# A change to a kernel

A Trainium2 kernel in raw Bass. Each change is traced through the code before it is run; then its result is given, and at the end why.

## The inputs

From the reference program:

~~~python
kernel_name = 'mk_xattn_ffn_d1_seqx_r4_8a6e81'
~~~

The reference program's inputs, by name, type and shape:

~~~text
x: float32 [16, 256, 256]
ctx_768: float32 [16, 77, 192]
L0_xattn_Wq: float32 [256, 512]
L0_xattn_Wk: float32 [192, 512]
L0_xattn_Wv: float32 [192, 512]
L0_xattn_Wo: float32 [512, 256]
L0_xattn_bo: float32 [256]
L0_ffn_wqkv: float32 [2, 256, 1536]
L0_ffn_q_scale: float32 [2, 64]
L0_ffn_k_scale: float32 [2, 64]
L0_ffn_wo: float32 [2, 512, 256]
L0_ffn_ln_g: float32 [2, 256]
L0_ffn_ln_b: float32 [2, 256]
L0_ffn_w1: float32 [2, 256, 1364]
L0_ffn_b1: float32 [2, 1364]
L0_ffn_w2: float32 [2, 682, 256]
L0_ffn_b2: float32 [2, 256]
~~~

## The kernel

This version passes the check below. Parts that the changes do not touch are left out, as marked.

~~~python
from contextlib import ExitStack
import numpy as np
import concourse.bass as bass
from concourse import mybir
F32 = mybir.dt.float32
F32R = mybir.dt.float32r
ALU = mybir.AluOpType
ACT = mybir.ActivationFunctionType
AX = mybir.AxisListType
P = 128
SEQS, T, D = 16, 256, 256
NT = T // P
KC = D // P
HEADS, DH = 8, 64
INNER = HEADS * DH
IC = INNER // P
CTX, CD = 77, 192
LAYERS = 2
ITEMS = LAYERS * SEQS
HID = int(D * 4 * 2 / 3)
FC = -(-HID // P)
TAIL = HID - (FC - 1) * P
TAIL_G = 64
W1C = 2 * (FC - 1) + 1
QKV = 3 * INNER
# ... lines 26 to 33 left out
WEIGHT = {name: n + 1 for n, name in enumerate(
    ["xq", "xo", "wo0", "w20", "qkv0", "w10", "qkv1", "wo1", "w11", "w21"])}
def rope_tables():
# ... lines 37 to 40 left out
    scale = (base[None, :] ** power[:, None]).astype(np.float32)
# ... lines 42 to 54 left out
def at(n, per, k):
    if isinstance(n, int):
        return n * per + k
    i, c = n
    return i * (2 * per) + (c * per + k)
def of_parity(n):
    return 16 * (n // 2 + 1) if isinstance(n, int) else n[0] * 16 + 16 * (n[1] // 2 + 1)
def plus(n, d):
    return n + d if isinstance(n, int) else (n[0], n[1] + d)
# ... lines 64 to 67 left out
def build(nc, x, ctx_in, xwq, xwk, xwv, xwo, xbo, wqkv, qsc, ksc, wo, lng, lnb, w1, b1, w2, b2, rope, mask, ident, out):
    ctx = ExitStack()
    with ctx:
        def sb(name, shape, dt=F32, where=ctx):
            return where.enter_context(nc.sbuf_tensor(name, shape, dt))
        def sem(name):
            return ctx.enter_context(nc.semaphore(name))
        y_dram = nc.dram_tensor("y_state", (SEQS, P, NT, D), F32, kind="Internal").ap()
        x1_dram = nc.dram_tensor("x1_state", (SEQS, P, NT, D), F32, kind="Internal").ap()
        pb = ctx.enter_context(nc.psum_tensor("pb", [P, 8, 512], F32))
# ... lines 78 to 85 left out
        b1_t = sb("b1_t", [P, LAYERS, 2, FC])
        lng_t = sb("lng_t", [P, LAYERS, KC])
        lnb_t = sb("lnb_t", [P, LAYERS, KC])
# ... lines 89 to 92 left out
        w1_hi = sb("w1_hi", [P, KC, W1C, P], F32R)
        w1_lo = sb("w1_lo", [P, KC, W1C, P], F32R)
        w2_hi = sb("w2_hi", [P, FC, D], F32R)
        w2_lo = sb("w2_lo", [P, FC, D], F32R)
        raw_a = sb("raw_a", [P, KC * QKV])
# ... lines 98 to 132 left out
        L = ctx.enter_context(ExitStack())
# ... lines 134 to 153 left out
        h_n = sb("h_n", [P, NT, D], where=L)
        h_hi = sb("h_hi", [P, KC, T], F32R, L)
        h_lo = sb("h_lo", [P, KC, T], F32R, L)
# ... lines 157 to 162 left out
        x_cur = sb("x_cur", [P, NT, D], where=L)
# ... lines 164 to 167 left out
        id_in, const_in = sem("id_in"), sem("const_in")
        raw_a_in, raw_b_in = sem("raw_a_in"), sem("raw_b_in")
        w_hi, w_lo = sem("w_hi"), sem("w_lo")
        const_made = sem("const_made")
        zero_made = sem("zero_made")
        x_load, c_load = [sem(f"x_load{u}") for u in range(2)], [sem(f"c_load{u}") for u in range(2)]
        x_bst, x_bmv = sem("x_bst"), sem("x_bmv")
        x_eps, x_rst = sem("x_eps"), sem("x_rst")
        x_norm = sem("x_norm")
        x_bias = sem("x_bias")
        x_tr, c_tr = sem("x_tr"), sem("c_tr")
        x_thi, x_tlo = sem("x_thi"), sem("x_tlo")
        c_cp = sem("c_cp")
        x_pq, x_pk, x_pv = sem("x_pq"), sem("x_pk"), sem("x_pv")
        x_cq, x_ck, x_cv = sem("x_cq"), sem("x_ck"), sem("x_cv")
        x_s, x_max, x_exp, x_rec, x_pn = sem("x_s"), sem("x_max"), sem("x_exp"), sem("x_rec"), sem("x_pn")
        x_ptr, x_ptc, x_av = sem("x_ptr"), sem("x_ptc"), sem("x_av")
        x_ohi, x_olo, x_wo = sem("x_ohi"), sem("x_olo"), sem("x_wo")
        x_res1, y_bst, y_bmv, y_eps, y_rst, y_norm = [sem(n) for n in (
            "x_res1", "y_bst", "y_bmv", "y_eps", "y_rst", "y_norm")]
        x1_store, y_store = sem("x1_store"), sem("y_store")
        stats_seen, scores_seen = sem("stats_seen"), sem("scores_seen")
        cur_load, res_load, orig_load, x2_store = [sem(n) for n in (
            "cur_load", "res_load", "orig_load", "x2_store")]
        pe_down, dve_down = sem("pe_down"), sem("dve_down")
        pe_xt, act_xhi, dve_xlo = sem("pe_xt"), sem("act_xhi"), sem("dve_xlo")
        pe_qkv, act_sq, act_v = sem("pe_qkv"), sem("act_sq"), sem("act_v")
        dve_ss, dve_cl, dve_rope = sem("dve_ss"), sem("dve_cl"), sem("dve_rope")
        pool_inv, pool_sum, pool_qk = sem("pool_inv"), sem("pool_sum"), sem("pool_qk")
        pe_qkt, act_qkt = sem("pe_qkt"), sem("act_qkt")
        pe_s, dve_max, act_exp, dve_rec, dve_pn = sem("pe_s"), sem("dve_max"), sem("act_exp"), sem("dve_rec"), sem("dve_pn")
# ... lines 199 to 205 stand in the diff
        x_rows = x.rearrange("s (t p) d -> s p t d", p=P)
        out_rows = out.rearrange("s (t p) d -> s p t d", p=P)
        def one(t, n):
            return t[bass.ds(n, 1)].rearrange("o p t d -> p (o t) d")
# ... lines 210 to 217 left out
        def x_roles(g):
            whole = isinstance(g, int)
            a = None if whole and g >= SEQS else g
            b = None if whole and not 1 <= g <= SEQS else plus(g, -1)
            d = None if whole and g < 2 else plus(g, -2)
            return a, b, d, (g if whole else g[1]) % 2
# ... lines 224 to 236 left out
        def l_roles(g):
            a = g if not isinstance(g, int) or g < ITEMS else None
            b = plus(g, -1) if not isinstance(g, int) or 1 <= g <= ITEMS else None
            c = plus(g, -2) if not isinstance(g, int) or 2 <= g <= ITEMS + 1 else None
            d = plus(g, -3) if not isinstance(g, int) or g >= 3 else None
            return a, b, c, d, (g if isinstance(g, int) else g[1]) % 2
        def has_next(a):
            return a is not None and not (isinstance(a, int) and a == ITEMS - 1)
        QKV_PLACE = {(0, 0): 1, (0, 1): 2, (0, 2): 3, (1, 0): 4, (1, 2): 5, (1, 1): 6}
        W1_BANK = [4, 0, 1, 2, 4, 0]
        S_BANK = [3, 4, 3, 4, 3, 4]
        PT_BANK = [5, 7, 5, 7, 5, 2]
        QT_BANK = [5, 4, 1, 2]
        def heads_of(u):
            return range(u // 2 * 4 + u % 2, u // 2 * 4 + 4, 2) if u < 4 else range(u % 2, HEADS, 2)
        def layer_of(n, layer):
            return n // SEQS if isinstance(n, int) else layer
        def seq_of(n, layer):
            return n % SEQS if isinstance(n, int) else n[0] * 2 + (n[1] - layer * SEQS)
# ... lines 256 to 262 stand in the diff
            nonlocal CONSTS
            def load_x(n):
                par = (n if isinstance(n, int) else n[1]) % 2
                sp.dma_start(x_in[:, par], one(x_rows, index(n))).then_inc(x_load[par], 16)
                sp.dma_start(c_in[0:CTX, par, 0:CD],
                             ctx_in[bass.ds(index(n), 1)].rearrange("o s d -> s (o d)")).then_inc(c_load[par], 16)
            sp.wait_ge(zero_made, 1)
            load_x(0)
            sp.dma_start(ones_at[:], ident).then_inc(id_in, 16)
            sp.dma_start(raw_a[:, 0:KC * INNER].rearrange("p (c n) -> p c n", c=KC),
                         xwq.rearrange("(c p) n -> p c n", p=P)).then_inc(raw_a_in, 16)
            sp.dma_start(raw_a[:, KC * INNER:KC * INNER + IC * D].rearrange("p (c n) -> p c n", c=IC),
                         xwo.rearrange("(c p) n -> p c n", p=P)).then_inc(raw_a_in, 16)
# ... lines 276 to 283 left out
            for layer in range(LAYERS):
                consts.append((b2_t[:, layer], b2[layer].partition_broadcast(P)))
                consts.append((b1_t[:, layer], b1[layer]))
                consts.append((lng_t[:, layer], lng[layer]))
                consts.append((lnb_t[:, layer], lnb[layer]))
# ... lines 289 to 293 left out
            for dst, src in consts:
                sp.dma_start(dst, src).then_inc(const_in, 16)
            CONSTS = 16 * len(consts)
# ... lines 297 to 304 left out
            def load_w1(layer):
                sp.dma_start(raw_a[:, 0:KC * W1C * P].rearrange("p (c n) -> p c n", c=KC),
                             w1[layer].rearrange("(c p) n -> p c n", p=P)).then_inc(raw_a_in, 16)
            load_b(0)
            def run_x(g):
                a, b, d, par = x_roles(g)
                if d is not None:
                    sp.wait_ge(x_res1, at(d, 1, 1))
                    sp.dma_start(one(x1_dram, index(d)), x1_x[:]).then_inc(x1_store, 16)
                    sp.wait_ge(y_norm, at(d, 1, 1))
                    sp.dma_start(one(y_dram, index(d)), y_x[:]).then_inc(y_store, 16)
                if not isinstance(g, int) or g < SEQS - 2:
                    sp.wait_ge(x_norm, at(a, 1, 1))
                    sp.wait_ge(x_bias, at(a, 1, 1))
                    sp.wait_ge(c_tr, at(a, 1, 1))
                    load_x(plus(a, 2))
                if isinstance(g, int) and g == 0:
                    sp.wait_ge(w_lo, WEIGHT["xo"])
                    load_qkv(0)
                if isinstance(g, int) and g == 1:
                    sp.wait_ge(w_lo, WEIGHT["qkv0"])
                    load_w1(0)
                    load_b(1)
                if isinstance(g, int) and g == SEQS - 1:
                    sp.wait_ge(y_store, 16 * (SEQS - 2))
                    sp.dma_start(x_cur[:], one(y_dram, 0)).then_inc(cur_load, 16)
                    sp.dma_start(x_res[:], one(y_dram, 0)).then_inc(res_load, 16)
                    sp.wait_ge(w_lo, WEIGHT["w10"])
# ... lines 333 to 335 left out
            with sp.Fori(1, SEQS // 2 - 2) as i:
                for u in range(2):
                    run_x((i, u + 1))
            for g in range(SEQS - 3, SEQS + 2):
                run_x(g)
            sp.wait_ge(x1_store, 16 * SEQS)
# ... lines 342 to 347 stand in the diff
                        sp.dma_start(x_res[:], one(y_dram, seq_of(b, layer))).then_inc(res_load, 16)
                if d is not None:
                    if layer_of(d, layer) == LAYERS - 1:
                        sp.wait_ge(dve_out, at(plus(d, -SEQS), 1, 1))
                        dst = out_rows
                    else:
                        sp.wait_ge(dve_x2, at(d, 1, 1))
                        dst = y_dram
# ... lines 356 to 364 stand in the diff
                    load_w1(1)
            l_iterations(sp, run_l, between)
            sp.wait_ge(x2_store, 16 * ITEMS)
        @block.tensor
        def _(pe):
            def bank(b):
                return pb[:, b]
            def split_product(dst, pairs):
                for n, (s_hi, s_lo, m_hi, m_lo) in enumerate(pairs):
                    for k, (s, m) in enumerate(((s_hi, m_hi), (s_hi, m_lo), (s_lo, m_hi))):
                        mm = pe.matmul(dst, s, m, start=(n == 0 and k == 0),
                                       stop=(n == len(pairs) - 1 and k == 2))
                return mm
            def turn_x(n):
                pe.wait_ge(cur_load, at(n, 16, 16))
                for c in range(KC):
                    for t in range(NT):
# ... lines 382 to 387 stand in the diff
                    for t in range(NT):
                        mm = pe.transpose(pb[:, 0, c * T + t * P:c * T + t * P + P], xn[:, t, c * P:c * P + P], id_f)
                mm.then_inc(x_tr, 1)
                pe.wait_ge(c_load[par], of_parity(a))
                for c in range(2):
                    mm = pe.transpose(pb[:, 1, c * P:c * P + CTX], c_in[0:CTX, par, c * P:c * P + P],
                                      id_f[0:CTX, 0:CTX])
                mm.then_inc(c_tr, 1)
            def x_scores(b, par, t):
# ... lines 397 to 401 left out
                for k in range(4):
                    for odd in range(2):
                        r = odd * DH
                        mm = pe.matmul(pb[:, 2 + odd, k * P:k * P + CTX], xq_t[r:r + DH, par, k, t * P:t * P + P],
                                       xk_t[r:r + DH, par, k, :], start=True, stop=True)
                        if k == 3:
                            mm.then_inc(x_s, 1)
            def x_probs(b, u):
# ... lines 410 to 412 left out
                for k in range(4):
                    mm = pe.transpose(pb[0:CTX, u % 2, k * P:k * P + P], x_p[:, u, k, :], id_f)
                mm.then_inc(x_ptr, 1)
            def x_values(b, par, t):
# ... lines 417 to 419 left out
                for k in range(4):
                    for odd in range(2):
                        h = 2 * k + odd
                        r, col = odd * DH, (k % 2) * T + t * P
                        mm = pe.matmul(pb[r:r + DH, 6 + k // 2, col:col + P], x_v[0:CTX, par, h * DH:h * DH + DH],
                                       x_pt[0:CTX, 2 * t + odd, k, :], start=True, stop=True)
                mm.then_inc(x_av, 1)
            def x_out(a, d):
# ... lines 428 to 433 left out
                for t in range(NT):
                    rows = slice(t * P, t * P + P)
                    mm = split_product(pb[:, 1, t * D:t * D + D],
# ... lines 437 to 439 left out
            def x_queries(a):
                pe.wait_ge(x_thi, at(a, 1, 1))
                pe.wait_ge(x_tlo, at(a, 1, 1))
                for c in range(IC):
                    cols = slice(c * P, c * P + P)
                    mm = split_product(pb[:, 4 + c // 2, (c % 2) * T:(c % 2) * T + T],
# ... lines 446 to 449 left out
            def x_keys_values(a):
# ... lines 451 to 453 left out
                for c in range(IC):
                    for k in range(2):
                        mm = pe.matmul(pb[:, 6, c * P:c * P + CTX], xk_w[:, k, c * P:c * P + P], c_t[:, k, :],
                                       start=(k == 0), stop=(k == 1))
                mm.then_inc(x_pk, 1)
                for k in range(2):
                    mm = pe.matmul(pb[0:CTX, 7, :], c_t[:, k, :], xv_w[:, k, :], start=(k == 0), stop=(k == 1))
                mm.then_inc(x_pv, 1)
            def run_x(g):
                a, b, d, par = x_roles(g)
                was = 1 - par
                if isinstance(g, int) and g == 0:
                    x_turn(0, 0)
                    pe.wait_ge(w_lo, WEIGHT["xq"])
# ... lines 468 to 483 left out
                if b is not None:
# ... lines 485 to 487 left out
                        pe.wait_ge(x_ck, at(a, 1, 1))
                        pe.wait_ge(x_cv, at(a, 1, 1))
                    for t in range(NT):
# ... lines 491 to 496 stand in the diff
                b = QKV_BANK[t, part]
                if (t, part) == (0, 0):
                    pe.wait_ge(act_xhi, at(a, 1, 1))
# ... lines 500 to 502 left out
                elif t == 0:
                    if isinstance(a, int) and a == 0:
                        pe.wait_ge(x_res1, SEQS)
                    else:
                        pe.wait_ge(act_qkt, at(plus(a, -1), 4, 3 if part == 1 else 4))
# ... lines 508 to 511 left out
                cols = slice(part * INNER, part * INNER + INNER)
                mm = split_product(bank(b), [(xt_hi[:, c * T + t * P:c * T + t * P + P],
                                              xt_lo[:, c * T + t * P:c * T + t * P + P],
                                              wqkv_hi[:, c, cols], wqkv_lo[:, c, cols]) for c in range(KC)])
                mm.then_inc(pe_qkv, 1)
            def shift_down(c):
                pe.wait_ge(dve_x1, at(c, 1, 1))
# ... lines 519 to 524 stand in the diff
                    pe.wait_ge(dve_max, at(b, UNITS, 5))
                for k in range(KC):
                    for t in range(NT):
                        mm = pe.transpose(pb[:, 3, k * T + t * P:k * T + t * P + P], h_n[:, t, k * P:k * P + P], id_f)
                mm.then_inc(pe_ht, 1)
            def hidden(a, b, c, m):
# ... lines 531 to 537 stand in the diff
                if m == 1 and a is not None:
                    pe.wait_ge(dve_rope, at(a, NT, NT))
                if m == 3 and b is not None:
                    pe.wait_ge(act_pt, at(b, UNITS, UNITS))
                if m >= 4:
                    pe.wait_ge(dve_hg, at(c, FC, m - 3))
                for part in range(2 if m < FC - 1 else 1):
                    n = 2 * m + part
                    mm = split_product(pb[:, W1_BANK[m], part * T:part * T + T],
                                       [(w1_hi[:, k, n], w1_lo[:, k, n], h_hi[:, k], h_lo[:, k]) for k in range(KC)])
                mm.then_inc(pe_w1, 1)
            def scores(b, j):
# ... lines 550 to 555 left out
                q_cols = slice(P, T) if win1 else slice(0, P)
                heads = 512 // keys
                for k in range(heads):
                    for u in (2 * j, 2 * j + 1):
                        h = heads_of(u)[k]
                        ch, r = h // 2, (h % 2) * DH
                        mm = pe.matmul(pb[:, S_BANK[u], k * keys:k * keys + keys], qk_t[r:r + DH, 0, ch, q_cols],
                                       qk_t[r:r + DH, 1, ch, 0:keys], start=True, stop=True)
                        if k == heads - 1:
                            mm.then_inc(pe_s, 1)
            def turn_p(a, b, d, u):
# ... lines 567 to 573 left out
                for k in range(4):
                    mm = pe.transpose(pb[:, PT_BANK[u], k * P:k * P + P], p_t[:, u % 4, k * P:k * P + P], id_f)
                mm.then_inc(pe_pt, 1)
            def weigh(b, c, par, j):
# ... lines 578 to 582 left out
                for k in range(2 if j < 2 else 4):
                    for t in range(NT if j < 2 else 1):
                        for u in (2 * j, 2 * j + 1):
# ... lines 586 to 588 left out
                            mm = pe.matmul(pb[r:r + DH, 6 + h // 4, col:col + P], v_t[:, par, t, h * DH:h * DH + DH],
                                           pt_t[:, u % 4, piece * P:piece * P + P],
                                           start=(t == 0), stop=(t == NT - 1 or j == 2))
                mm.then_inc(pe_av, 1)
            def feed(c, d, k):
                if k == 0:
                    if isinstance(d, int) and d == SEQS:
                        pe.wait_ge(w_lo, WEIGHT["w21"])
# ... lines 597 to 600 left out
                for t in range(NT):
                    rows = slice(t * P, t * P + P)
                    for j, (s, m) in enumerate(((hg_hi, w2_hi), (hg_hi, w2_lo), (hg_lo, w2_hi))):
                        mm = pe.matmul(pb[:, 7, t * D:t * D + D], s[:, k, rows], m[:, k],
                                       start=(k == 0 and j == 0 and t == 0), stop=(k == FC - 1 and j == 2 and t == NT - 1))
                if k == FC - 1:
                    mm.then_inc(pe_w2, 1)
            def out_product(c, half):
                pe.wait_ge(dve_olo, at(c, 2, half + 1))
                if half == 0 and isinstance(c, int) and c == SEQS:
                    pe.wait_ge(w_lo, WEIGHT["wo1"])
                for t in range(NT):
                    rows = slice(t * P, t * P + P)
                    for k in (2 * half, 2 * half + 1):
                        for j, (s, m) in enumerate(((o_hi, wo_hi), (o_hi, wo_lo), (o_lo, wo_hi))):
                            mm = pe.matmul(pb[:, 6, t * D:t * D + D], s[:, k, rows], m[:, k],
                                           start=(k == 0 and j == 0 and t == 0), stop=(k == IC - 1 and j == 2 and t == NT - 1))
                if half:
# ... lines 619 to 625 stand in the diff
            def turn_qk(a, b, c, k):
                if k == 0:
                    pe.wait_ge(pool_qk, at(a, NT, NT))
                elif k == 1 and c is not None:
# ... lines 630 to 634 left out
                for j in range(2):
                    for t in range(NT):
                        col = (2 * k + j) * P
                        mm = pe.transpose(pb[:, QT_BANK[k], j * T + t * P:j * T + t * P + P],
                                          r_cos[:, t, col:col + P], id_f)
                mm.then_inc(pe_qkt, 1)
# ... lines 641 to 706 left out
            def between(g):
                if g == 0:
                    pe.wait_ge(w_lo, WEIGHT["w10"])
                elif g == SEQS:
                    pe.wait_ge(w_lo, WEIGHT["qkv1"])
            l_iterations(pe, run_l, between)
        @block.scalar
        def _(act):
            def split_hi(name, src, dst):
                nc.scalar.activation(dst, src, ACT.Copy).then_inc(w_hi, 1)
# ... lines 717 to 722 stand in the diff
                if g == 1:
                    act.wait_ge(raw_a_in, 48)
                    cols = slice(m * INNER, m * INNER + INNER)
                    e = nc.scalar.activation(wqkv_hi[:, :, cols], raw_a[:].rearrange("p (c n) -> p c n", c=KC)[:, :, cols],
# ... lines 727 to 735 stand in the diff
                act.wait_ge(x_tr, at(a, 1, 1))
                nc.scalar.activation(xn_hi[:].rearrange("p c t -> p (c t)"), pb[:, 0], ACT.Copy).then_inc(x_thi, 1)
                act.wait_ge(c_tr, at(a, 1, 1))
                nc.scalar.activation(c_t[:], pb[:, 1, 0:2 * P].rearrange("p (c n) -> p c n", c=2)[:, :, 0:CTX],
                                     ACT.Copy).then_inc(c_cp, 1)
            def x_exps(b, u):
                act.wait_ge(x_max, at(b, XUNITS, u + 1))
                if later(b):
                    act.wait_ge(x_ptr, at(plus(b, -1), XUNITS, u + 1))
                for k in range(4):
                    e = nc.scalar.activation(x_p[:, u, k, :], pb[:, 2 + u % 2, k * P:k * P + CTX], ACT.Exp,
                                             bias=x_nm[:, u, k:k + 1], scale=1.0, accum_out=x_sum[:, u, k:k + 1])
                e.then_inc(x_exp, 1)
            def x_probs_copy(b, u):
                act.wait_ge(x_ptr, at(b, XUNITS, u + 1))
                nc.scalar.activation(x_pt[0:CTX, u].rearrange("p k n -> p (k n)"), pb[0:CTX, u % 2],
                                     ACT.Copy).then_inc(x_ptc, 1)
            def run_x(g):
# ... lines 754 to 760 left out
                if a is not None:
                    for k in range(2):
                        act.wait_ge(x_pq, at(a, 2, k + 1))
                        nc.scalar.activation(xq_t[:, par, 2 * k:2 * k + 2].rearrange("p c t -> p (c t)"), pb[:, 4 + k],
                                             ACT.Copy, scale=DH ** -0.5).then_inc(x_cq, 1)
# ... lines 766 to 773 left out
                if a is not None:
                    act.wait_ge(x_pk, at(a, 1, 1))
                    nc.scalar.activation(xk_t[:, par], pb[:, 6].rearrange("p (c n) -> p c n", c=IC)[:, :, 0:CTX],
                                         ACT.Copy).then_inc(x_ck, 1)
                    act.wait_ge(x_pv, at(a, 1, 1))
                    nc.scalar.activation(x_v[0:CTX, par], pb[0:CTX, 7], ACT.Copy).then_inc(x_cv, 1)
                if b is not None:
# ... lines 781 to 783 left out
                    for k in range(2):
                        nc.scalar.activation(xo_hi_t[:, 2 * k:2 * k + 2].rearrange("p c t -> p (c t)"), pb[:, 6 + k],
                                             ACT.Copy).then_inc(x_ohi, 1)
                if a is not None and not (isinstance(a, int) and a == SEQS - 1):
                    x_turned(plus(a, 1))
                if isinstance(g, int) and g == 0:
                    act.wait_ge(raw_b_in, 32)
                    split_hi("wo0", raw_b[:, 0:IC * D].rearrange("p (c n) -> p c n", c=IC), wo_hi[:])
                    split_hi("w20", raw_b[:, IC * D:].rearrange("p (c n) -> p c n", c=FC), w2_hi[:])
            x_iterations(act, run_x)
            def x_hi(n):
                act.wait_ge(pe_xt, at(n, 1, 1))
                dst = shifted(xt_hi)
                nc.scalar.activation(dst, pb[:, 3].rearrange("p (c t) -> p c t", c=KC), ACT.Copy).then_inc(act_xhi, 1)
            def square(a, t, part):
                act.wait_ge(pe_qkv, at(a, 6, QKV_PLACE[t, part]))
                if part == 0 and t == 1:
                    act.wait_ge(dve_ss, at(a, NT, 1))
                elif part == 0 and later(a):
                    act.wait_ge(dve_ss, at(plus(a, -1), NT, NT))
                nc.scalar.activation(qk_sq[:, part * INNER:part * INNER + INNER], pb[:, part], ACT.Square).then_inc(act_sq, 1)
# ... lines 805 to 818 stand in the diff
                w = W1_BANK[m]
                if m < FC - 1:
                    e = nc.scalar.activation(gl[:, m % 3], pb[:, w, T:2 * T], ACT.Gelu, bias=b1_t[:, ly, 1, m:m + 1])
                else:
                    e = nc.scalar.activation(gl[0:TAIL, m % 3], pb[TAIL_G:TAIL_G + TAIL, w, 0:T], ACT.Gelu,
                                             bias=b1_t[TAIL_G:TAIL_G + TAIL, ly, 1, m:m + 1])
                e.then_inc(act_gelu, 1)
            def probs_copy(b, u):
# ... lines 827 to 829 left out
                elif u in (0, 2) and later(b):
                    act.wait_ge(pe_av, at(plus(b, -1), 3, 3 if u == 0 else 2))
                nc.scalar.activation(pt_t[:, u % 4], pb[:, PT_BANK[u]], ACT.Copy).then_inc(act_pt, 1)
            def exps(b, j):
# ... lines 834 to 836 left out
                for k in range(heads):
                    pu = p_t[:, j % 4, k * keys:k * keys + keys]
                    e = nc.scalar.activation(pu, pu, ACT.Exp, bias=s_nm[:, j, k:k + 1], scale=-1.0,
                                             accum_out=s_sum[:, j, k:k + 1])
                e.then_inc(act_exp, 1)
            def out_hi(b):
                act.wait_ge(pe_av, at(b, 3, 3))
                for k in range(2):
                    nc.scalar.activation(o_hi[:, 2 * k:2 * k + 2].rearrange("p c t -> p (c t)"), pb[:, 6 + k],
                                         ACT.Copy).then_inc(act_ohi, 1)
            def copy_qk(a, k):
                act.wait_ge(pe_qkt, at(a, 4, k + 1))
                nc.scalar.activation(qk_t[:, k // 2, 2 * (k % 2):2 * (k % 2) + 2].rearrange("p c t -> p (c t)"),
                                     pb[:, QT_BANK[k]], ACT.Copy).then_inc(act_qkt, 1)
            def next_weights(g, m):
                if not isinstance(g, int):
                    return
                if g == SEQS - 1 and m < 3:
                    act.wait_ge(raw_a_in, 80)
# ... lines 856 to 859 left out
                    if m == 2:
                        e.then_inc(w_hi, 1)
                if g == SEQS + 1 and m == 0:
                    act.wait_ge(raw_b_in, 64)
                    act.wait_ge(pe_wo, SEQS)
                    split_hi("wo1", raw_b[:, 0:IC * D].rearrange("p (c n) -> p c n", c=IC), wo_hi[:])
                if g == SEQS + 2 and m == 0:
                    act.wait_ge(pe_w2, SEQS)
                    split_hi("w21", raw_b[:, IC * D:].rearrange("p (c n) -> p c n", c=FC), w2_hi[:])
            def run_l(g, layer=None):
# ... lines 870 to 880 left out
                    exps(b, 3)
                if a is not None:
                    square(a, 1, 0)
                if b is not None:
# ... lines 885 to 891 stand in the diff
                    probs_copy(b, 1)
                    probs_copy(b, 2)
                    probs_copy(b, 3)
                    exps(b, 5)
# ... lines 896 to 907 left out
                if has_next(a):
                    x_hi(plus(a, 1))
# ... lines 910 to 918 left out
            def between(g):
                if g == 0:
                    x_hi(0)
# ... lines 922 to 934 stand in the diff
                for t in range(NT):
                    e = nc.vector.bn_aggr(mean_var[:, t], stats[:, t])
                e.then_inc(s_out, 1)
            def x_lo(n):
                dve.wait_ge(act_xhi, at(n, 1, 1))
                nc.vector.tensor_tensor(shifted(xt_lo), pb[:, 3].rearrange("p (c t) -> p c t", c=KC),
                                        shifted(xt_hi).bitcast(F32), ALU.subtract).then_inc(dve_xlo, 1)
# ... lines 942 to 947 left out
            def x_normed(a, par):
                dve.wait_ge(x_rst, at(a, 1, 1))
                dve.wait_ge(x_bmv, at(a, 1, 1))
                if later(a):
                    dve.wait_ge(x_tr, at(plus(a, -1), 1, 1))
                for t in range(NT):
                    e = nc.vector.tensor_scalar(xn[:, t], x_in[:, par, t], x_mv[:, 0, t, 0:1], x_rs[:, 0, t:t + 1],
                                                ALU.subtract, ALU.mult)
                e.then_inc(x_norm, 1)
            def x_turned_lo(a):
                dve.wait_ge(x_thi, at(a, 1, 1))
                nc.vector.tensor_tensor(xn_lo[:].rearrange("p c t -> p (c t)"), pb[:, 0],
                                        xn_hi[:].rearrange("p c t -> p (c t)").bitcast(F32),
                                        ALU.subtract).then_inc(x_tlo, 1)
# ... lines 962 to 971 left out
            def run_x(g):
# ... lines 973 to 988 left out
                if d is not None:
                    dve.wait_ge(x_wo, at(d, 1, 1))
                    dve.wait_ge(x_bias, at(d, 1, 1))
                    if later(d):
                        dve.wait_ge(x1_store, at(plus(d, -1), 16, 16))
                    nc.vector.tensor_tensor(x1_x[:].rearrange("p t d -> p (t d)"), pb[:, 1],
                                            x_b[:, par].rearrange("p t d -> p (t d)"), ALU.add).then_inc(x_res1, 1)
# ... lines 996 to 1000 left out
                if ahead:
                    x_stats(plus(a, 1), 1 - par)
# ... lines 1003 to 1005 left out
                if d is not None:
                    dve.wait_ge(y_rst, at(d, 1, 1))
                    dve.wait_ge(y_bmv, at(d, 1, 1))
                    if later(d):
                        dve.wait_ge(y_store, at(plus(d, -1), 16, 16))
                    for t in range(NT):
                        e = nc.vector.tensor_scalar(y_x[:, t], x1_x[:, t], x_mv[:, 1, t, 0:1], x_rs[:, 1, t:t + 1],
                                                    ALU.subtract, ALU.mult)
# ... lines 1014 to 1016 left out
                if ahead:
                    x_normed(plus(a, 1), 1 - par)
                if b is not None:
                    x_norm_probs(b, 3)
# ... lines 1021 to 1028 stand in the diff
                        hi = xo_hi_t[:, 2 * k:2 * k + 2].rearrange("p c t -> p (c t)")
                        nc.vector.tensor_tensor(xo_lo_t[:, 2 * k:2 * k + 2].rearrange("p c t -> p (c t)"), pb[:, 6 + k],
                                                hi.bitcast(F32), ALU.subtract).then_inc(x_olo, 1)
                if ahead:
                    x_turned_lo(plus(a, 1))
                if isinstance(g, int) and g == 0:
                    dve.wait_ge(const_in, CONSTS)
                    for layer in range(LAYERS):
                        for j, tab in enumerate((cos_t, sin_t)):
                            nc.vector.tensor_tensor(
                                tab[:, layer].rearrange("p t j d -> p t (j d)"),
                                rope_raw[:, j].rearrange("p t j d -> p t (j d)"),
                                sc_t[:, layer, j].rearrange("p j d -> p (j d)").unsqueeze(1).broadcast_to([P, NT, 2 * DH]),
                                ALU.mult).then_inc(const_made, 1)
                    split_lo("wo0", raw_b[:, 0:IC * D].rearrange("p (c n) -> p c n", c=IC), wo_hi[:], wo_lo[:])
                    split_lo("w20", raw_b[:, IC * D:].rearrange("p (c n) -> p c n", c=FC), w2_hi[:], w2_lo[:])
            x_iterations(dve, run_x)
            def residual(c):
                dve.wait_ge(pe_wo, at(c, 1, 1))
                dve.wait_ge(res_load, at(c, 16, 16))
                if later(c):
                    dve.wait_ge(pool_x1b, at(plus(c, -1), 1, 1))
                nc.vector.tensor_tensor(x1[:, :, 0:3:2], pb[:, 6].rearrange("p (t c n) -> p t c n", t=NT, c=KC),
# ... lines 1052 to 1057 stand in the diff
                    e = nc.vector.bn_stats(l_st[:, t], x1[:, t, 0:2].rearrange("p c n -> p (c n)"))
                e.then_inc(dve_bst, 1)
                aggregate(l_mv, l_st, dve_bst, dve_bmv, c)
            def norm_h(c):
                dve.wait_ge(pool_rst, at(c, 1, 1))
                dve.wait_ge(dve_bmv, at(c, 1, 1))
                for t in range(NT):
                    e = nc.vector.tensor_scalar(h_n[:, t], x1[:, t, 0:2].rearrange("p c n -> p (c n)"), l_mv[:, t, 0:1],
# ... lines 1066 to 1076 stand in the diff
                                        ALU.add).then_inc(dve_ss, 1)
                dve.wait_ge(dve_ss, at(a, NT, t + 1))
                nc.vector.tensor_scalar(n_cl[:, t], n_sq[:, t], NORM_MIN_SQ, None, ALU.max).then_inc(dve_cl, 1)
            def rotate(a, t, layer):
                dve.wait_ge(act_sq, at(a, 4, 2 * t + 2))
                ly = layer_of(a, layer)
                half = DH // 2
                qk = pb[:, 0:2].rearrange("p j (h d) -> p j h d", d=DH)
                for j in range(2):
                    nc.vector.tensor_tensor(r_cos[:, t, j * INNER:j * INNER + INNER].rearrange("p (h d) -> p h d", d=DH),
                                            qk[:, j], cos_t[:, ly, t, j].unsqueeze(1).broadcast_to([P, HEADS, DH]), ALU.mult)
                for s in range(2):
                    o = r_sin[:, t].rearrange("p (j h d) -> p j h d", j=2, d=DH)[:, :, :, s * half:s * half + half]
                    i = qk[:, :, :, half - s * half:DH - s * half]
                    w = sin_t[:, ly, t, :, s * half:s * half + half].unsqueeze(2).broadcast_to([P, 2, HEADS, half])
                    e = nc.vector.tensor_tensor(o, i, w, ALU.mult)
                e.then_inc(dve_rope, 1)
            def maxes(b, j):
# ... lines 1095 to 1100 left out
                elif later(b):
                    dve.wait_ge(pe_pt, at(plus(b, -1), UNITS, UNITS))
# ... lines 1103 to 1108 left out
            def norm_probs(b, u):
                heads = 2 if u < 4 else 4
                dve.wait_ge(act_exp, at(b, UNITS, u + 1))
                nc.vector.reciprocal(s_inv[:, u, 0:heads], s_sum[:, u, 0:heads]).then_inc(dve_rec, 1)
                dve.wait_ge(dve_rec, at(b, UNITS, u + 1))
                pu = p_t[:, u % 4].rearrange("p (k n) -> p k n", k=heads)
                nc.vector.tensor_tensor(pu, pu, s_inv[:, u, 0:heads].unsqueeze(2).broadcast_to(
                    [P, heads, 512 // heads]), ALU.mult).then_inc(dve_pn, 1)
            def gate(c, m, layer):
                ly = layer_of(c, layer)
                rows = P if m < FC - 1 else TAIL
                dve.wait_ge(act_gelu, at(c, FC, m + 1))
                if m == 0 and later(c):
                    dve.wait_ge(pool_hglo, at(plus(c, -1), FC, FC))
                nc.vector.scalar_tensor_tensor(out=hg[0:rows, m], in0=pb[0:rows, W1_BANK[m], 0:T],
                                               scalar=b1_t[0:rows, ly, 0, m:m + 1], in1=gl[0:rows, m % 3],
                                               op0=ALU.add, op1=ALU.mult).then_inc(dve_hg, 1)
# ... lines 1126 to 1129 left out
            def second_residual(d, par, layer):
                dve.wait_ge(pe_w2, at(d, 1, 1))
                dve.wait_ge(pool_x1b, at(d, 1, 1))
                if not isinstance(d, int) or d >= 2:
                    dve.wait_ge(x2_store, at(plus(d, -2), 16, 16))
                nc.vector.tensor_tensor(x2[:, par].rearrange("p t d -> p (t d)"), pb[:, 7],
                                        x1b[:].rearrange("p t d -> p (t d)"), ALU.add).then_inc(dve_x2, 1)
                if layer_of(d, layer) == LAYERS - 1:
                    dve.wait_ge(dve_x2, at(d, 1, 1))
                    dve.wait_ge(orig_load, at(plus(d, -SEQS), 16, 16))
                    nc.vector.tensor_tensor(x2[:, par], x2[:, par], x_orig[:], ALU.add).then_inc(dve_out, 1)
            def out_lo(b, k):
                dve.wait_ge(act_ohi, at(b, 2, k + 1))
                hi = o_hi[:, 2 * k:2 * k + 2].rearrange("p c t -> p (c t)")
                nc.vector.tensor_tensor(o_lo[:, 2 * k:2 * k + 2].rearrange("p c t -> p (c t)"), pb[:, 6 + k],
                                        hi.bitcast(F32), ALU.subtract).then_inc(dve_olo, 1)
# ... lines 1146 to 1153 stand in the diff
                    maxes(b, 0)
# ... lines 1155 to 1164 stand in the diff
                if c is not None:
                    stats_h(c)
                if b is not None:
                    norm_probs(b, 1)
                    maxes(b, 4)
                    norm_probs(b, 2)
                if c is not None:
                    norm_h(c)
                if b is not None:
                    norm_probs(b, 3)
                if d is not None:
                    second_residual(d, 1 - par, layer)
                if b is not None:
                    norm_probs(b, 4)
                if c is not None:
                    split_h(c)
                if b is not None:
# ... lines 1182 to 1191 stand in the diff
                    gate(c, 2, layer)
                if has_next(a):
                    x_lo(plus(a, 1))
                if c is not None:
# ... lines 1196 to 1207 left out
                if isinstance(g, int) and g == SEQS - 1:
                    split_lo("qkv1", raw_a[:].rearrange("p (c n) -> p c n", c=KC), wqkv_hi[:], wqkv_lo[:])
                if isinstance(g, int) and g == SEQS + 1:
                    split_lo("wo1", raw_b[:, 0:IC * D].rearrange("p (c n) -> p c n", c=IC), wo_hi[:], wo_lo[:])
                if isinstance(g, int) and g == SEQS + 2:
                    split_lo("w21", raw_b[:, IC * D:].rearrange("p (c n) -> p c n", c=FC), w2_hi[:], w2_lo[:])
# ... lines 1214 to 1220 left out
        def _(pool):
# ... lines 1222 to 1265 left out
            def residual_bias(c, d, layer):
                ly = layer_of(c, layer)
# ... lines 1268 to 1302 left out
def kernel(x, ctx_768, L0_xattn_Wq, L0_xattn_Wk, L0_xattn_Wv, L0_xattn_Wo, L0_xattn_bo, L0_ffn_wqkv, L0_ffn_q_scale,
# ... lines 1304 to 1315 left out
    for m in range(FC):
        n = P if m < FC - 1 else TAIL
        for part in range(2):
            src = slice(part * HID + m * P, part * HID + m * P + n)
# ... lines 1320 to 1342 left out
~~~

## The check

Each version is built for the chip and then run in the instruction-level simulator with its race detector on. The run must end, and the outputs must be finite and agree with the reference within bounds. A version can fail by a data race, a semaphore race, a deadlock, NaN or inf, wrong values, a read of memory that it has not written, or a refusal by the build. The simulator fills memory that was never written with NaN and refuses most reads of bytes that still belong to an earlier tile.

## Change 1, to the kernel above

~~~diff
--- before.py
+++ after.py
@@ -199,7 +199,8 @@
         pe_pt, act_pt, pe_av, act_ohi, dve_olo = sem("pe_pt"), sem("act_pt"), sem("pe_av"), sem("act_ohi"), sem("dve_olo")
         pe_wo, dve_x1, pool_x1b = sem("pe_wo"), sem("dve_x1"), sem("pool_x1b")
         dve_bst, dve_bmv, pool_eps, pool_rst, dve_h = [sem(n) for n in ("dve_bst", "dve_bmv", "pool_eps", "pool_rst", "dve_h")]
-        pe_ht, act_h, dve_hhi, dve_hlo = sem("pe_ht"), sem("act_h"), sem("dve_hhi"), sem("dve_hlo")
+        pe_ht, act_hhi, dve_hlo = sem("pe_ht"), sem("act_hhi"), sem("dve_hlo")
+        pe_b1, dve_b1 = sem("pe_b1"), sem("dve_b1")
         pe_w1, act_gelu, dve_hg, dve_hghi, pool_hglo = [sem(n) for n in ("pe_w1", "act_gelu", "dve_hg", "dve_hghi", "pool_hglo")]
         pe_w2, dve_x2, dve_out = sem("pe_w2"), sem("dve_x2"), sem("dve_out")
         CONSTS = 0
@@ -256,7 +257,6 @@
         def shifted(t):
             whole = t[:]
             return bass.AP(tensor=whole.tensor, offset=whole.offset, ap=[list(whole.ap[0]), [T + 1, KC], [1, T]])
-        h_f = h_n[:].rearrange("p t d -> p (t d)").rearrange("p (c t) -> p c t", c=KC)
         block = ctx.enter_context(nc.Block())
         @block.sync
         def _(sp):
@@ -342,6 +342,9 @@
             sp.wait_ge(y_store, 16 * SEQS)
             def run_l(g, layer=None):
                 a, b, c, d, par = l_roles(g)
+                if has_next(a):
+                    sp.wait_ge(pe_xt, at(a, 1, 1))
+                    sp.dma_start(x_cur[:], one(y_dram, seq_of(plus(a, 1), layer))).then_inc(cur_load, 16)
                 if c is not None:
                     sp.wait_ge(dve_x1, at(c, 1, 1))
                     if b is not None:
@@ -356,9 +359,6 @@
                     sp.dma_start(one(dst, seq_of(d, layer)), x2[:, 1 - par]).then_inc(x2_store, 16)
                     if c is not None and layer_of(c, layer) == LAYERS - 1:
                         sp.dma_start(x_orig[:], one(x1_dram, seq_of(c, layer))).then_inc(orig_load, 16)
-                if has_next(a):
-                    sp.wait_ge(pe_xt, at(a, 1, 1))
-                    sp.dma_start(x_cur[:], one(y_dram, seq_of(plus(a, 1), layer))).then_inc(cur_load, 16)
             def between(g):
                 if g == SEQS:
                     sp.wait_ge(w_lo, WEIGHT["qkv1"])
@@ -382,6 +382,14 @@
                         mm = pe.transpose(pb[:, 3, c * T + t * P:c * T + t * P + P], x_cur[:, t, c * P:c * P + P], id_f)
                 mm.then_inc(pe_xt, 1)
             pe.wait_ge(id_in, 16)
+            def shift_of_hidden(layer, dst):
+                pe.wait_ge(raw_a_in, 64 if layer == 0 else 96)
+                w1_raw = raw_a[:, 0:KC * W1C * P].rearrange("p (c m n) -> p c m n", c=KC, n=P)
+                for n in range(W1C):
+                    for k in range(KC):
+                        mm = pe.matmul(dst[:, n:n + 1], w1_raw[:, k, n], lnb_t[:, layer, k:k + 1],
+                                       start=(k == 0), stop=(k == KC - 1))
+                mm.then_inc(pe_b1, 1)
             def x_turn(a, par):
                 pe.wait_ge(x_norm, at(a, 1, 1))
                 for c in range(KC):
@@ -491,6 +499,8 @@
                         x_values(b, was, t)
                 if a is not None and not (isinstance(a, int) and a == SEQS - 1):
                     x_turn(plus(a, 1), 1 - par)
+                if isinstance(g, int) and g == 2:
+                    shift_of_hidden(0, pb[:, 2, 500:500 + W1C])
             x_iterations(pe, run_x)
             QKV_BANK = {(0, 0): 0, (0, 1): 1, (0, 2): 2, (1, 0): 0, (1, 1): 1, (1, 2): 2}
             def project(a, d, t, part):
@@ -519,6 +529,8 @@
                 pe.matmul(pb[:, 6, 0:P], down_f, x1[:, 0, 2], start=True, stop=True)
                 pe.matmul(pb[:, 6, P:2 * P], down_f, x1[:, 1, 2], start=True, stop=False)
                 pe.matmul(pb[:, 6, P:2 * P], carry_f, x1[:, 0, 2], start=False, stop=True).then_inc(pe_down, 1)
+                if isinstance(c, int) and c == SEQS:
+                    shift_of_hidden(1, pb[:, 6, T:T + W1C])
             def turn_h(b, c):
                 pe.wait_ge(dve_h, at(c, 1, 1))
                 if b is not None:
@@ -531,7 +543,7 @@
                 if m == 0:
                     if isinstance(c, int) and c == SEQS:
                         pe.wait_ge(w_lo, WEIGHT["w11"])
-                    pe.wait_ge(dve_hhi, at(c, 1, 1))
+                    pe.wait_ge(act_hhi, at(c, 1, 1))
                     pe.wait_ge(dve_hlo, at(c, 1, 1))
                     if b is not None:
                         pe.wait_ge(dve_max, at(b, UNITS, UNITS))
@@ -619,7 +631,8 @@
                     mm.then_inc(pe_wo, 1)
             def turn_next(a, b, c):
                 if c is not None:
-                    pe.wait_ge(act_h, at(c, KC, KC))
+                    pe.wait_ge(act_hhi, at(c, 1, 1))
+                    pe.wait_ge(dve_hlo, at(c, 1, 1))
                 elif b is not None:
                     pe.wait_ge(dve_max, at(b, UNITS, 5))
                 turn_x(plus(a, 1))
@@ -717,6 +730,12 @@
             act.wait_ge(raw_a_in, 32)
             split_hi("xq", raw_a[:, 0:KC * INNER].rearrange("p (c n) -> p c n", c=KC), xq_hi[:])
             split_hi("xo", raw_a[:, KC * INNER:KC * INNER + IC * D].rearrange("p (c n) -> p c n", c=IC), xo_hi[:])
+            def split_gained(layer, chunks):
+                w1_raw = raw_a[:, 0:KC * W1C * P].rearrange("p (c m n) -> p c m n", c=KC, n=P)
+                for k in range(KC):
+                    e = nc.scalar.activation(w1_hi[:, k, chunks], w1_raw[:, k, chunks], ACT.Copy,
+                                             scale=lng_t[:, layer, k:k + 1])
+                return e
             def split_third(g, m):
                 if not isinstance(g, int) or not 1 <= g <= 2:
                     return
@@ -727,9 +746,9 @@
                                              ACT.Copy)
                 else:
                     act.wait_ge(raw_a_in, 64)
-                    chunks = slice(m * 4, min(m * 4 + 4, W1C))
-                    e = nc.scalar.activation(w1_hi[:, :, chunks], raw_a[:, 0:KC * W1C * P].rearrange(
-                        "p (c m n) -> p c m n", c=KC, n=P)[:, :, chunks], ACT.Copy)
+                    if m == 0:
+                        act.wait_ge(const_in, CONSTS)
+                    e = split_gained(0, slice(m * 4, min(m * 4 + 4, W1C)))
                 if m == 2:
                     e.then_inc(w_hi, 1)
             def x_turned(a):
@@ -805,14 +824,13 @@
             def copy_v(a, t, par):
                 act.wait_ge(pe_qkv, at(a, 6, QKV_PLACE[t, 2]))
                 nc.scalar.activation(v_t[:, par, t], pb[:, 2], ACT.Copy).then_inc(act_v, 1)
-            def scale_h(c, layer):
+            def h_hi_part(c):
                 act.wait_ge(pe_ht, at(c, 1, 1))
-                ly = layer_of(c, layer)
-                for k in range(KC):
-                    nc.scalar.activation(h_f[:, k], pb[:, 3, k * T:k * T + T], ACT.Identity,
-                                         bias=lnb_t[:, ly, k:k + 1], scale=lng_t[:, ly, k:k + 1]).then_inc(act_h, 1)
+                nc.scalar.activation(h_hi[:].rearrange("p c t -> p (c t)"), pb[:, 3], ACT.Copy).then_inc(act_hhi, 1)
             def gelu(c, m, layer):
                 ly = layer_of(c, layer)
+                if isinstance(c, int) and c % SEQS == 0 and m == 0:
+                    act.wait_ge(dve_b1, 2 * ly + 2)
                 act.wait_ge(pe_w1, at(c, FC, m + 1))
                 if m >= 3 or later(c):
                     act.wait_ge(dve_hg, at(c, FC, m - 2))
@@ -885,7 +903,7 @@
                     probs_copy(b, 0)
                     exps(b, 4)
                 if c is not None:
-                    scale_h(c, layer)
+                    h_hi_part(c)
                 if a is not None:
                     square(a, 1, 1)
                 if b is not None:
@@ -922,13 +940,27 @@
                 elif g == SEQS + 2:
                     act.wait_ge(raw_a_in, 96)
                     act.wait_ge(pe_w1, FC * SEQS)
-                    split_hi("w11", raw_a[:, 0:KC * W1C * P].rearrange("p (c m n) -> p c m n", c=KC, n=P), w1_hi[:])
+                    split_gained(1, slice(0, W1C)).then_inc(w_hi, 1)
             l_iterations(act, run_l, between)
         @block.vector
         def _(dve):
             def split_lo(name, src, hi, lo):
                 dve.wait_ge(w_hi, WEIGHT[name])
                 nc.vector.tensor_tensor(lo, src, hi.bitcast(F32), ALU.subtract).then_inc(w_lo, 1)
+            def split_gained(layer, name):
+                dve.wait_ge(w_hi, WEIGHT[name])
+                w1_raw = raw_a[:, 0:KC * W1C * P].rearrange("p (c m n) -> p c m n", c=KC, n=P)
+                for k in range(KC):
+                    e = nc.vector.scalar_tensor_tensor(out=w1_lo[:, k], in0=w1_raw[:, k], scalar=lng_t[:, layer, k:k + 1],
+                                                       in1=w1_hi[:, k].bitcast(F32), op0=ALU.mult, op1=ALU.subtract)
+                e.then_inc(w_lo, 1)
+            def add_shift(layer, src):
+                dve.wait_ge(pe_b1, layer + 1)
+                whole = b1_t[:, layer, :, 0:FC - 1]
+                nc.vector.tensor_tensor(whole, src[:, 0:W1C - 1].rearrange("p (m j) -> p j m", j=2), whole,
+                                        ALU.add).then_inc(dve_b1, 1)
+                last = b1_t[:, layer, :, FC - 1]
+                nc.vector.tensor_tensor(last, src[:, W1C - 1:W1C].broadcast_to([P, 2]), last, ALU.add).then_inc(dve_b1, 1)
             def aggregate(mean_var, stats, s_stats, s_out, n):
                 dve.wait_ge(s_stats, at(n, 1, 1))
                 dve.sem_inc(stats_seen, 1)
@@ -1021,8 +1053,8 @@
                 if isinstance(g, int) and g == 1:
                     split_lo("qkv0", raw_a[:].rearrange("p (c n) -> p c n", c=KC), wqkv_hi[:], wqkv_lo[:])
                 if isinstance(g, int) and g == 2:
-                    split_lo("w10", raw_a[:, 0:KC * W1C * P].rearrange("p (c m n) -> p c (m n)", c=KC, n=P),
-                             w1_hi[:].rearrange("p c m n -> p c (m n)"), w1_lo[:].rearrange("p c m n -> p c (m n)"))
+                    add_shift(0, pb[:, 2, 500:500 + W1C])
+                    split_gained(0, "w10")
                 if b is not None:
                     for k in range(2):
                         dve.wait_ge(x_ohi, at(b, 2, k + 1))
@@ -1052,6 +1084,8 @@
                                         x_res[:].rearrange("p t (c n) -> p t c n", c=KC), ALU.add).then_inc(dve_x1, 1)
             def stats_h(c):
                 dve.wait_ge(pe_down, at(c, 1, 1))
+                if isinstance(c, int) and c == SEQS:
+                    add_shift(1, pb[:, 6, T:T + W1C])
                 nc.vector.tensor_copy(x1[:, :, 1], pb[:, 6, 0:2 * P].rearrange("p (t n) -> p t n", t=NT)).then_inc(dve_down, 1)
                 dve.wait_ge(dve_down, at(c, 1, 1))
                 for t in range(NT):
@@ -1066,11 +1100,9 @@
                                                 l_rs[:, t:t + 1], ALU.subtract, ALU.mult)
                 e.then_inc(dve_h, 1)
             def split_h(c):
-                dve.wait_ge(act_h, at(c, KC, KC))
-                flat = lambda t: t.rearrange("p c t -> p (c t)")
-                nc.vector.tensor_copy(flat(h_hi[:]), flat(h_f)).then_inc(dve_hhi, 1)
-                dve.wait_ge(dve_hhi, at(c, 1, 1))
-                nc.vector.tensor_tensor(flat(h_lo[:]), flat(h_f), flat(h_hi[:]).bitcast(F32), ALU.subtract).then_inc(dve_hlo, 1)
+                dve.wait_ge(act_hhi, at(c, 1, 1))
+                nc.vector.tensor_tensor(h_lo[:].rearrange("p c t -> p (c t)"), pb[:, 3],
+                                        h_hi[:].rearrange("p c t -> p (c t)").bitcast(F32), ALU.subtract).then_inc(dve_hlo, 1)
             def squares(a, t):
                 dve.wait_ge(act_sq, at(a, 4, 2 * t + 2))
                 nc.vector.tensor_reduce(n_sq[:, t], qk_sq[:].rearrange("p (h d) -> p h d", d=DH), AX.X,
@@ -1146,8 +1178,7 @@
             def run_l(g, layer=None):
                 a, b, c, d, par = l_roles(g)
                 if isinstance(g, int) and g == SEQS + 2:
-                    split_lo("w11", raw_a[:, 0:KC * W1C * P].rearrange("p (c m n) -> p c (m n)", c=KC, n=P),
-                             w1_hi[:].rearrange("p c m n -> p c (m n)"), w1_lo[:].rearrange("p c m n -> p c (m n)"))
+                    split_gained(1, "w11")
                 if a is not None:
                     squares(a, 0)
                 if b is not None:
@@ -1155,10 +1186,10 @@
                     maxes(b, 1)
                 if a is not None:
                     rotate(a, 0, layer)
+                if b is not None:
+                    norm_probs(b, 0)
                 if c is not None:
                     residual(c)
-                if b is not None:
-                    norm_probs(b, 0)
                 if b is not None:
                     maxes(b, 2)
                     maxes(b, 3)
@@ -1182,10 +1213,10 @@
                     maxes(b, 5)
                 if a is not None:
                     rotate(a, 1, layer)
+                if b is not None:
+                    norm_probs(b, 5)
                 if a is not None:
                     squares(a, 1)
-                if b is not None:
-                    norm_probs(b, 5)
                 if c is not None:
                     gate(c, 0, layer)
                     gate(c, 1, layer)
~~~

### Trace

1. The hunks in order.
- Semaphores: `act_h`, `dve_hhi` removed; `act_hhi`, `pe_b1`, `dve_b1` added.
- The view `h_f` of `h_n` is removed.
- SP `run_l`: the `x_cur` load (wait `pe_xt`, increment `cur_load`) moves from last to first.
- PE: new `shift_of_hidden`, reading `raw_a` and `lnb_t`, incrementing `pe_b1`; called at X trip g=2 into `pb[:, 2, 500:511]` and in `shift_down(16)` into `pb[:, 6, 256:267]`.
- PE `hidden` and `turn_next` wait on `act_hhi` and `dve_hlo`.
- ACT: `split_gained` writes `w1_hi` scaled by `lng_t`; `h_hi_part` copies bank 3 to `h_hi`; `gelu` waits on `dve_b1`.
- DVE: `split_gained` writes `w1_lo`; `add_shift` updates `b1_t`; `split_h` reads bank 3; `norm_probs(b, 0)` and `norm_probs(b, 5)` each move one call earlier.

2. Sizes. HID=682, FC=6, TAIL=42, W1C=11. `w1_raw` takes 2·11·128=2816 of 3072 columns. Columns 500..510 fit a 512-column bank. The count of semaphores grows by one; SBUF does not grow. `raw_a_in`: xq 16, xo 32, qkv0 48, w1(0) 64, qkv1 80, w1(1) 96, so both waits name the right load.

3. Algebra. Hidden = Σ_d W1[d,n]·(g_d·h_d + b_d) + b1. W1 rows lie on partitions, chunk k, so `scale=lng_t[:, layer, k:k + 1]` scales row d. The matmul gives `dst[p, n]` = Σ_d W1[d, chunk n, p]·lnb[d]. Chunk n=2m+part matches `"p (m j) -> p j m"`. Chunk 10 holds value rows 0..41 and gate rows 64..105, so broadcasting it to both parts serves both `gate` and `gelu`. The rows outside those ranges in `b1_t` come from a full-slice DMA; the host packing is partly left out. The arithmetic agrees.

4. Written bits. Each column n has `start` at k=0, then k=1 adds at once. Later starts clear bits only, per the Trainium skill, PSUM — Partial Sum Buffer, and the finished columns keep their data. In `shift_down(16)` the groups in columns 0..255 have ended before it. Both operands are fp32 in SBUF, output [128,1] fp32 in PSUM; `add_shift` has one PSUM input. Legal as printed.

5. Does PE know `lnb_t` has landed at g=2? `shift_of_hidden` waits only on `raw_a_in` ≥ 64, a different DMA. The chain: DVE at g=0 runs `dve.wait_ge(const_in, CONSTS)` then `split_lo("w20")`; at g=1 DVE runs `x_normed(2)` and increments `x_norm`; PE `x_turn(2)` waits on `x_norm` ≥ 3 at the end of g=1. That wait precedes the matmuls, so the read of `lnb_t` is ordered. ACT gains its own `const_in` wait for `lng_t`.

6. Bank 2 at X trip g=2 (a=2, b=1, d=0), earlier users. `x_exps(1, u)` reads bank `2 + u % 2`. Before the shift PE runs `x_values(1, was, t)` for both t, which need `x_pt`, made after `x_ptr`, `x_pn` and `x_exp`; the waits on `x_pn` and `x_exp` are in left-out lines. DVE max reads precede the exps through `x_max`. PE also runs `x_turn(3)`, waiting `x_norm` ≥ 4, from `x_normed(3)`. The score readers of sequence 1 are finished on this chain.

7. Bank 2, later user: can `x_scores(2, ...)` at g=3 write bank 2 while `add_shift(0)` reads it? DVE order at g=2: `x_norm_probs(1, 3)`, `add_shift`, `split_gained`, the `x_olo` pair, then `x_turned_lo(3)`, which increments `x_tlo` to 4. However `add_shift` waits on `pe_b1` ≥ 1, issued after `x_turn(3)`; `x_values` precede it on PE, so no cycle forms. At g=3 PE's order of `x_scores`, `x_queries` and `x_out` lies in lines 468 to 483, and the waits of `x_scores` in 397 to 401; both are left out. `x_queries(3)` waits on `x_tlo` ≥ 4, after `add_shift`. Whether scores come before it is not printed. This stays open.

8. `raw_a` reuse. SP overwrites it after `w_lo` ≥ 6 (`"w10"`). DVE increments that in `split_gained(0)`, after `add_shift(0)` waited on `pe_b1`, so PE's reads are complete. For layer 1 nothing reloads `raw_a`. The shift for layer 1 comes at c=16, g=18; `load_w1(1)` is issued at `between(16)` after `w_lo` ≥ 7, produced at g=15. No cycle.

9. Bank 6 at c=16. PE increments `pe_down` and then writes columns 256..266. `stats_h(16)` waits `pe_down`, then `pe_b1` ≥ 2, before both its reads and the `tensor_copy`, so no DVE read overlaps the writes. `residual(16)` read the bank before `dve_x1`, which `shift_down` waits on. The next PE writer of bank 6 is `weigh`; `dve_down` is incremented by the copy after `add_shift`, so a wait on it covers both.

10. `b1_t` for layer 1. `gelu(16, 0)` waits `dve_b1` ≥ 4; `gate(16, 0)` waits on `act_gelu`, ordered after. For layer 0 the value is 2, met long before. The two adds touch disjoint m. c=0 and c=16 must be integer trips; the existing tests `c == SEQS` need the same.

11. Bank 3, new DVE reader. `split_h` waits `act_hhi`, so ACT's read ends first. `turn_next` waits both semaphores before `turn_x` overwrites bank 3. For c=30 and c=31 `has_next(a)` is false. Next bank 3 writers are `scores(31, 0)` at g=32 and `turn_h(31)` at g=33, both after `hidden(c, 0)`, which waits on both. Closed by those two waits.

12. Removed waits. `act_h` ordered ACT's write of `h_n`; now only `norm_h` writes it. `norm_h(c+1)` overwrites after `turn_h(c)`: DVE's `split_h(c)` waited `act_hhi`, which followed `pe_ht`. `h_hi(c+1)` overwrites what `hidden(c)` read: ACT's earlier `gelu(c, 5)` waited `pe_w1` at FC·c+6. `h_lo` likewise through `gate`. `h_hi` read by `split_h(c)` is covered via `pe_ht` of c+1, after `dve_h`.

13. Moved `x_cur` load. At trip g the wait is `pe_xt` ≥ a+1, from `turn_x(a)` in trip g−1, so it is met early and the WAR on `x_cur` holds. The source is `y_dram[seq(a+1)]`. Layer 0: written in the X phase, covered by `y_store`; item n's store to the same row comes at trip n+3, after the load finished. Layer 1: item 16+s loads at trip 15+s; its row was stored at trip s+3. Is completion known to SP? `second_residual(d)` waits `x2_store` for d−2, and SP waits `dve_x2` for d, or `dve_out` when d is of layer 1; by trip 14+s SP has seen d=11+s, covering stores up to 9+s. Closed with margin. `cur_load` has one load in flight at a time.

14. DVE reorders. `norm_probs(b, 0)` before `residual(c)`: it needs `exps(b, 0)`, which needs `maxes(b, 0)`, already issued. `norm_probs(b, 5)` before `squares(a, 1)`: ACT order is `square(a,1,1)`, three `probs_copy`, `exps(b,5)`; these need `dve_pn` up to unit 3 and `maxes(b,5)`, all earlier. `square(a,1,0)` needs `squares(a,0)`, also earlier. A PE dependence of those on `dve_x1` or `dve_ss` is not printed.

15. Weighing. No printed line gives a certain fault. The riskiest new access is the DVE read of `pb[:, 2, 500:511]` against the next score matmuls; the printed closer is `pe.wait_ge(x_tlo, at(a, 1, 1))`, provided it precedes the scores. A race there is possible, not shown. The forecast is a pass.

Verdict before the run: it passes the check (chance of passing: 62 in 100).

### Result

The version failed with a data race.

~~~text
PsumBankConflict: PSUM bank conflict (core 0): DVE READ(pb) and the earlier PE WRITE(pb) both use PSUM bank 2, partitions 0-31, and nothing orders them: the earlier instruction is PE instruction #275 and engine DVE is only synchronized with PE instructions through #268.
Prior Instruction I-774 :  PE Matmult out=[dt.float32@pb_set+1408:[[4096, 128], [1, 77]]] in=[dt.float32@xk_t_set+231:[[616, 64], [1, 77]], dt.float32@xq_t_set+768:[[2048, 64], [1, 128]]] start_tensor_calc=True stop_tensor_calc=True tile_size=(64, 128) tile_position=(0, 0)  update:S[x_s]++1
Current Instruction I-10111 : DVE TensorTensor wait:S[pe_b1]>=1 out=[dt.float32@b1_t_set:[[24, 128], [6, 2], [1, 5]]] in=[dt.float32@pb_set+1524:[[4096, 128], [1, 2], [2, 5]], dt.float32@b1_t_set:[[24, 128], [6, 2], [1, 5]]] op=AluOpType.add  update:S[dve_b1]++1
~~~

## Trying a fix

Step 7 left this race open. PE #268 is the last shift matmul, which raises `pe_b1`; #275 is the `k == 3`, even-head matmul of `x_scores(2, 2, 0)`. PE must wait for both increments of `add_shift(0)`, so `dve_b1` 2, directly after the shift. Bank 6 has `dve_down` (step 9).

~~~diff
--- before.py
+++ after.py
@@ -502,4 +502,5 @@
                 if isinstance(g, int) and g == 2:
                     shift_of_hidden(0, pb[:, 2, 500:500 + W1C])
+                    pe.wait_ge(dve_b1, 2)
             x_iterations(pe, run_x)
             QKV_BANK = {(0, 0): 0, (0, 1): 1, (0, 2): 2, (1, 0): 0, (1, 1): 1, (1, 2): 2}
~~~

Both DVE reads of bank 2 now end before PE enters trip 3, whatever the order of calls there. The wait should not deadlock: `add_shift(0)` needs nothing that PE issues after the shift. Increments 3 and 4 of `dve_b1` follow `pe_b1` 2, hence this wait, so the count is safe. The remaining risk is a second fault in the new layer code, such as the bank 6 read at c=16, whose closing wait is likely but not printed. Chance of passing: 85 in 100.

The patched version passed the check.

The pass confirms that holding PE until `dve_b1` reaches 2 removes the conflict; the patched version was not run on a chip. It cures the fault and gives up only the overlap of the two adds with PE's next trip. One argument is wrong: in "`x_scores(2, 2, 0)`" the second should be 0, since `was = 1 - par` is 0 at g=3. The order of calls at g=3 stands in left-out lines 468 to 483, but the numbers agree with it: #275 is the seventh PE instruction after #268, and the matmul named is the seventh of `x_scores`. The wait need not stand directly after the shift; it has only to precede PE's next write to bank 2.

## Why change 1 failed

Two engines may not access one bank × quadrant at once, even at disjoint columns. The message and the Trainium skill, PSUM — Partial Sum Buffer, agree on this.

Before the change no printed reader of bank 2 in the X phase reached column 500, and the waits that guard the score readers are left out.

By that page a chip is harmed if the two accesses overlap in time: status 1004 and wrong values read into `b1_t` (not run).

The trace in hindsight. Step 7 asked the right question and ended "This stays open." Step 15 then forecast a pass on `pe.wait_ge(x_tlo, at(a, 1, 1))`, "provided it precedes the scores". That order is not printed, and the message shows that it does not order the scores after the read; the wait belongs to `x_queries`, not `x_scores`.

The diff showed the gap. `add_shift` signals only `dve_b1`, whose sole waiter is ACT's `gelu`. PE's older waits were written before this reader existed, so they could cover it only by chance. Step 15 did name this access the riskiest, but an open conflict with no printed closer should have turned the forecast to a failure.

Step 9's "a wait on it covers both" also rests on an unprinted `dve_down` wait. The patched version keeps those lines, and the check reported nothing there.

Step 11 miscounts. `has_next(a)` is false for c=29 too (g=31, a=31), and `scores(31, 0)` at g=32 is covered by `hidden(29, 0)` of the trip before.

To carry over. When a change borrows spare columns of a PSUM bank that is in use and adds a DVE or ACT reader there, find the next access to that bank × quadrant by each other engine, here PE's next write, and quote a wait ahead of it that is met only after the new read. Disjoint columns give no protection within a bank × quadrant.
